# A change to a kernel

A Trainium2 kernel in raw Bass. Each change is traced through the code before it is run; then its result is given, and at the end why.

## The inputs

From the reference program:

~~~python
kernel_name = 'mk_hybrid_d1_jaxref_r8_308b24'
~~~

The reference program's inputs, by name, type and shape:

~~~text
L0_attn_a_x: float32 [4, 1024, 128]
L0_attn_a_w_qkv: float32 [128, 384]
L0_attn_a_w_proj: float32 [128, 128]
L0_attn_b_wq: float32 [128, 128]
L0_attn_b_bq: float32 [128]
L0_attn_b_wk: float32 [128, 128]
L0_attn_b_bk: float32 [128]
L0_attn_b_wv: float32 [128, 128]
L0_attn_b_bv: float32 [128]
L0_attn_b_wo: float32 [128, 128]
L0_attn_b_bo: float32 [128]
L0_attn_b_rot_cos: float32 [512, 4]
L0_attn_b_rot_sin: float32 [512, 4]
L0_ffn_router_w: float32 [8, 128]
L0_ffn_w1_all: float32 [8, 128, 128]
L0_ffn_w2_all: float32 [8, 128, 128]
~~~

## The kernel

This version passes the check below. Parts that the changes do not touch are left out, as marked.

~~~python
from contextlib import ExitStack
import numpy as np
import concourse.bass as bass
from concourse import mybir
F32 = mybir.dt.float32
BF16 = mybir.dt.bfloat16
U32 = mybir.dt.uint32
ALU = mybir.AluOpType
ACT = mybir.ActivationFunctionType
AX = mybir.AxisListType
P = 128
BATCH, T, C = 4, 1024, 128
HEADS = 16
D = C // HEADS
TOKENS = BATCH * T
TILES = TOKENS // P
CHUNK = 512
CT = CHUNK // P
CHUNKS = TOKENS // CHUNK
EXPERTS = 8
EPS = 1e-5
SCALE = float(np.float32(D) ** np.float32(-0.5))
PARTS = 3
PRODUCTS = PARTS * PARTS * D
MROW = 96
KROWS = MROW + PARTS
QUAD = 4
QUADS = HEADS // QUAD
KB = T // P
HT = T // HEADS
VW = D + 1
# ... lines 32 to 37 stand in the diff
def apart(engine, passed):
    engine.sem_inc(passed, 1)
def chunks(engine, steps, ahead=1):
    pairs = (CHUNKS - 1 - ahead) // 2
    steps(0, 0)
    with engine.Fori(0, pairs) as i:
        for k in (1, 2):
            steps(i, k)
    for k in range(2 * pairs + 1, CHUNKS):
        steps(0, k)
def follows(i, k, ahead=1):
    return not isinstance(i, int) or 2 * i + k + ahead < CHUNKS
def tile(X, i, k, u):
    return X[:, bass.ds(i * (2 * CHUNK) + (k * CHUNK + u * C), C)]
def layer_norm(sb, sem, X, xn, normed, transposed, passed, scaled_by_act):
    stats = sb("stats", [P, 2, CT, 6], F32)
    mv = sb("mv", [P, 2, CT, 2], F32)
    std = sb("std", [P, 2, CT], F32)
    rstd = sb("rstd", [P, 2, CT], F32)
    measured = sem("measured")
    merged = sem("merged")
    var_ready = sem("var_ready")
    std_ready = sem("std_ready")
    rstd_ready = sem("rstd_ready")
    centred = sem("centred")
    def take_stats(dve, i, k):
        p = k % 2
        if k >= 2:
            dve.wait_ge(normed, i * (2 * CT) + CT * (k - 1))
        for u in range(CT):
            dve.bn_stats(stats[:, p, u, :], tile(X, i, k, u)).then_inc(measured, 1)
        dve.wait_ge(measured, i * (2 * CT) + CT * (k + 1))
        apart(dve, passed)
        for u in range(CT):
            dve.bn_aggr(mv[:, p, u, :], stats[:, p, u, :]).then_inc(merged, 1)
        dve.wait_ge(merged, i * (2 * CT) + CT * (k + 1))
        dve.tensor_scalar(std[:, p, :], mv[:, p, :, 1], EPS, None, ALU.add).then_inc(var_ready, 1)
    def take_root(act, i, k):
        act.wait_ge(var_ready, i * 2 + (k + 1))
        act.activation(std[:, k % 2, :], std[:, k % 2, :], ACT.Sqrt).then_inc(std_ready, 1)
    def invert(dve, i, k):
        dve.wait_ge(std_ready, i * 2 + (k + 1))
        dve.reciprocal(rstd[:, k % 2, :], std[:, k % 2, :]).then_inc(rstd_ready, 1)
    def centre(pool, i, k):
# ... lines 82 to 85 left out
        x = X[:, bass.ds(i * (2 * CHUNK) + k * CHUNK, CHUNK)].rearrange("p (u c) -> p u c", c=C)
# ... lines 87 to 101 left out
STORES = 16 * 2 * PARTS
def load_quad(sp, Q, K, qk_parts, loaded, causal, b, q):
    for i in range(PARTS):
        for s, buf in enumerate((Q[q], K[q])):
            for j in range(PARTS):
                part = i if s == 0 else j
                row = (PARTS * i + j) * D
                if causal:
                    src = qk_parts[s][part].rearrange("(g d) t -> d g t", d=D)[
                        :, QUAD * q:QUAD * (q + 1), bass.ds(b * T, T)]
                else:
                    src = qk_parts[s][part].rearrange("h (d g) t -> d h (g t)", d=D)[
                        :, bass.ds(b * HEADS + QUAD * q, QUAD), :]
                dst = buf[row:row + D, :].rearrange("p (j t) -> p j t", t=T)
                sp.dma_start(dst, src).then_inc(loaded[q], 16)
def project(nc, outer, name, X, W, V, qk_parts, parts, stored, ident, early, arrivals={}, load_inputs=None,
            before=None, weights_ready=None, after=None):
# ... lines 119 to 122 left out
    with ExitStack() as ctx:
        def sb(n, shape, dt):
            return ctx.enter_context(nc.sbuf_tensor(f"{name}_{n}", shape, dt))
        def psum(n, shape, dt=F32):
            return ctx.enter_context(nc.psum_tensor(f"{name}_{n}", shape, dt))
        def sem(n):
            return outer.enter_context(nc.semaphore(f"{name}_{n}"))
# ... lines 130 to 139 left out
        passed = sem("passed")
        take_stats, take_root, invert, centre, scale = layer_norm(
            sb, sem, X, xn, normed, transposed, passed, True)
# ... lines 143 to 154 left out
        def _(sp):
            if load_inputs is not None:
                load_inputs(sp)
            for p in range(2):
                sp.sem_inc(stored[p], 16)
            def steps(i, k):
                p = k % 2
                sp.wait_ge(part3, i * 4 + (2 * k + 2 + 4))
                for s in range(2):
                    for r in range(PARTS):
# ... lines 165 to 171 left out
                        sp.dma_start(dst, src).then_inc(stored[p], 16)
                if isinstance(i, int) and k == CHUNKS - 3:
                    for c in range(2):
                        sp.wait_ge(stored[c], STORES + 16)
                    early(sp)
            chunks(sp, steps, 2)
        @block.gpsimd
        def _(pool):
# ... lines 180 to 188 left out
            def steps(i, k):
# ... lines 190 to 199 left out
            chunks(pool, steps, 2)
            third_parts(0, CHUNKS - 1)
        @block.scalar
        def _(act):
# ... lines 204 to 217 left out
            def steps(i, k):
# ... lines 219 to 235 left out
            chunks(act, steps, 2)
            second_parts(0, CHUNKS - 1)
        @block.vector
        def _(dve):
# ... lines 240 to 256 left out
            if before is not None:
                before(dve)
            stats_of(0, 1)
            invert(dve, 0, 1)
            def steps(i, k):
# ... lines 262 to 266 left out
                for s in range(2):
# ... lines 268 to 270 left out
                    if rope:
                        half = slice(p * CHUNK, (p + 1) * CHUNK)
                        for w, (to, table) in enumerate(((full, W["cos"]), (turned, W["sin"]))):
# ... lines 274 to 289 left out
            chunks(dve, steps, 2)
            rests(0, CHUNKS - 1)
            if after is not None:
                after(dve)
        @block.tensor
        def _(pe):
            pe.sem_inc(v_ready, 2)
            def transpose(i, k):
                pe.wait_ge(normed, i * (2 * CT) + (CT * k + CT))
                if k:
                    pe.wait_ge(xT_ready, i * 2 + k)
                for u in range(CT):
                    last = pe.transpose(psT[:, flat(u)], xn[:, k % 2, flat(u)], ident)
                last.then_inc(transposed, 1)
            transpose(0, 0)
            if weights_ready is not None:
                pe.wait_ge(*weights_ready)
            def steps(i, k):
                p = k % 2
                pe.wait_ge(xT_ready, i * 2 + (k + 1))
                for w, side in enumerate(sides):
# ... lines 311 to 328 left out
            chunks(pe, steps)
def feed_forward(nc, outer, name, X, W, ident, out_dma):
    with ExitStack() as ctx:
        def sb(n, shape, dt):
            return ctx.enter_context(nc.sbuf_tensor(f"{name}_{n}", shape, dt))
        def psum(n, shape, dt=F32):
            return ctx.enter_context(nc.psum_tensor(f"{name}_{n}", shape, dt))
        def sem(n):
            return outer.enter_context(nc.semaphore(f"{name}_{n}"))
# ... lines 338 to 348 left out
        at = sb("at", [P, CT, 2], F32)
# ... lines 350 to 361 left out
        passed = sem("passed")
        take_stats, take_root, invert, centre, scale = layer_norm(
            sb, sem, X, xn, normed, transposed, passed, False)
# ... lines 365 to 377 left out
        if out_dma is not None:
            @block.sync
            def _(sp):
                def steps(i, k):
                    sp.wait_ge(added, i * (2 * E * CT) + ((k + 1) * E * CT + CT * YS))
                    out_dma(sp, i, k, out_stored)
                chunks(sp, steps)
                sp.wait_ge(out_stored, 32 * CHUNKS)
        @block.gpsimd
        def _(pool):
            centre(pool, 0, 0)
            scale(pool, 0, 0)
            def steps(i, k):
# ... lines 391 to 393 left out
            chunks(pool, steps)
        @block.scalar
        def _(act):
# ... lines 397 to 411 left out
            def steps(i, k):
# ... lines 413 to 425 left out
            chunks(act, steps)
            square(0, E * CHUNKS - 1)
        @block.vector
        def _(dve):
# ... lines 430 to 432 left out
            def find_top(i, k):
# ... lines 434 to 438 left out
                apart(dve, passed)
# ... lines 440 to 446 left out
                dve.tensor_copy(at[:, :, :], top_at[:, :, 0:2]).then_inc(gate_step, 1)
                dve.wait_ge(gate_step, base + 10)
                for c in range(2):
                    dve.tensor_tensor(chosen[:, c, :, :], W["iota"], wide(at[:, :, c]),
                                      ALU.is_equal).then_inc(gate_step, 1)
            def weigh(i, k):
# ... lines 453 to 470 left out
            weigh(0, 0)
            def steps(i, k):
                if follows(i, k):
                    take_stats(dve, i, k + 1)
                if k > 0:
                    weigh(i, k)
                for e in range(E):
# ... lines 478 to 480 left out
                    for u in range(CT):
                        x = tile(X, i, k, u)
# ... lines 483 to 488 left out
            chunks(dve, steps)
        @block.tensor
        def _(pe):
            pe.sem_inc(y_ready, HS)
            def transpose(i, k):
                pe.wait_ge(normed, i * (2 * CT) + (CT * k + CT))
                for u in range(CT):
                    last = pe.transpose(psT[:, flat(u)], xn[:, k % 2, flat(u)], ident)
                last.then_inc(transposed, 1)
            def route(i, k):
                pe.wait_ge(xT_ready, i * 2 + (k + 1))
                for u in range(CT):
                    mm = pe.matmul(psR[:, u * E:(u + 1) * E], xT[:, k % 2, flat(u)], W["router"],
                                   start=True, stop=True)
                mm.then_inc(routed, 1)
            def outputs(i, n):
                pe.wait_ge(hidden_ready, i * (2 * E) + (n + 1 + 2))
                pe.wait_ge(added, i * (2 * E * CT) + (n * CT + CT))
                for u in range(CT):
                    mm = pe.matmul(psY[:, n % YS, flat(u)], hidden[:, n % HS, flat(u)], W["w2"][:, n % E, :],
                                   start=True, stop=True)
                mm.then_inc(y_ready, 1)
            transpose(0, 0)
            route(0, 0)
            def steps(i, k):
                for e in range(E):
                    n = E * k + e
                    pe.wait_ge(relued, i * (2 * E) + (n + 1))
                    pe.matmul(psH[:, n % PH, :], W["w1"][:, e, :], xT[:, k % 2, :], start=True, stop=True
                              ).then_inc(h_ready, 1)
                    if n >= LAG:
                        outputs(i, n - LAG)
                    if e == XT_AT and follows(i, k):
                        transpose(i, k + 1)
                    if e == ROUTE_AT and follows(i, k):
                        route(i, k + 1)
            chunks(pe, steps)
            for n in range(E * CHUNKS - LAG, E * CHUNKS):
                outputs(0, n)
USES = ("max", "turn_max", "turn_out", "turn_batch", "project")
def uses(steps):
    return sum(s[0] in USES for s in steps)
def max_units(causal):
    units = []
    for qt in range(KB):
        keys = P * (qt + 1) if causal else T
        for half in range(-(-keys // CHUNK)):
            n = min(CHUNK, keys - CHUNK * half)
            heads = min(QUAD, CHUNK // n) if n != 3 * P else 1
# ... lines 538 to 569 stand in the diff
                steps.append(("turn_batch", (s - 8) // 2))
            if project and s in (13, 15):
                steps.append(("project", (s - 13) // 2))
            if s == first_half + 9:
                steps.append(("turn_out", 0, 0))
# ... lines 575 to 587 stand in the diff
        self.start = {r: sum(uses(plans[x]) for x in plans if x < r) for r in plans}
    def ready(self, b, r, use):
        return b * self.per_round + (self.base + self.start[r] + use)
    def slot(self, r, use):
        return (self.start[r] + use) % MAX_SLOTS
    def freed(self, b, r, use):
        at = self.start[r] + use
        if at >= MAX_SLOTS:
            return b * self.per_round + (self.base + at + 1 - MAX_SLOTS)
        return b * self.per_round + self.base if self.base else None
def attend(nc, outer, name, causal, X, V, Q, K, qk_parts, stored, loaded, w_out, bias_out, ident, ident_bf, mask, x_dram, max_dram):
    with ExitStack() as ctx:
        def sb(n, shape, dt):
            return ctx.enter_context(nc.sbuf_tensor(f"{name}_{n}", shape, dt))
        def psum(n, shape, dt=F32):
            return ctx.enter_context(nc.psum_tensor(f"{name}_{n}", shape, dt))
        def sem(n):
            return outer.enter_context(nc.semaphore(f"{name}_{n}"))
# ... lines 606 to 615 stand in the diff
        out_nT = sb("out_nT", [P, 2, CHUNK], F32)
        psA = psum("psA", [P, MAX_SLOTS, CHUNK])
        psB = psum("psB", [P, SCORE_SLOTS, CHUNK])
        psO = psum("psO", [P, CHUNK])
        NLOAD = 2 * PARTS * PARTS
        set_up = sem("set_up")
        values_ready = sem("values_ready")
        a_ready = sem("a_ready")
        a_free = sem("a_free")
        b_ready = sem("b_ready")
        exp_done = sem("exp_done")
        masked = sem("masked")
        c_done = sem("c_done")
        out_copied = sem("out_copied")
        neg_ready = sem("neg_ready")
        max_step = sem("max_step")
        MAX_STEPS = 4
        rows_stored = sem("rows_stored")
        rows_loaded = sem("rows_loaded")
        inverted = sem("inverted")
        x_stored = sem("x_stored")
        x_loaded = sem("x_loaded")
# ... lines 638 to 652 stand in the diff
        middle = Round(round_plans, uses(first_plan), PER_ROUND)
        end = Round(last_plans, uses(first_plan), PER_ROUND)
        def rounds(engine, quad):
            quad(first, 0, 0)
            with engine.Fori(0, BATCH - 1) as b:
                for r in range(1, QUADS + 1):
                    quad(middle, b, r)
            for r in range(1, QUADS + 1):
                quad(end, BATCH - 1, r)
        def exists(rnd, r, by):
            return rnd is not end or r + by < QUADS
        def batch_quad(b, r):
            return b + r // QUADS, r % QUADS
        def span(buf, rows, j, start, n):
            return buf[0:rows, j * T + start:j * T + start + n]
        def behind(h, kb):
            return max(0, P * kb - CHUNK * h) if causal else 0
        block = ctx.enter_context(nc.Block())
        @block.sync
        def _(sp):
            def load(b, q):
                load_quad(sp, Q, K, qk_parts, loaded, causal, b, q)
            load(0, 1)
            if x_dram is not None:
                sp.dma_start(x_dram.rearrange("(t p) c -> p t c", p=P),
                             X[:, :].rearrange("p (t c) -> p t c", c=C)).then_inc(x_stored, 16)
                sp.wait_ge(x_stored, 16)
                for b in range(BATCH):
                    for g in range(2):
                        sp.dma_start(X[g * HT:(g + 1) * HT, b * KB * C:(b + 1) * KB * C]
                                     .rearrange("p (k c) -> p k c", c=C),
                                     x_order(x_dram, b, g)).then_inc(x_loaded, 16)
            def quad(rnd, b, r):
                if rnd.base:
                    sp.wait_ge(a_ready, rnd.ready(b, r, 0))
                if rnd is first:
                    for p in range(2):
                        sp.wait_ge(stored[p], STORES * (CHUNKS // 2) + 16)
                if exists(rnd, r, 2):
                    load(*batch_quad(b, r + 2))
                use = 0
                for step in rnd.plans[r]:
# ... lines 695 to 705 stand in the diff
        def _(pool):
            def copy_values(b, q):
                if causal:
                    src = V[:, bass.ds(b * P, P), :].rearrange("p (k h) w -> p k h w", h=HEADS)[
                        :, :, QUAD * q:QUAD * (q + 1), :]
                    dst = values[:, q % 2].rearrange("p (k j) w -> p k j w", j=QUAD)
                else:
# ... lines 713 to 732 stand in the diff
                if exists(rnd, r, 1):
                    if rnd.base:
                        pool.wait_ge(c_done, b * (QUADS * G) + (r * G + WEIGHT_GROUPS))
                        apart(pool, passed)
                    copy_values(*batch_quad(b, r + 1))
                unit = 0
                for step in rnd.plans[r]:
                    if step[0] == "scores":
                        if causal and step[2] >= 4 * step[1]:
                            pool.wait_ge(exp_done, b * (QUADS * U) + (r * U + unit + 1 + SCORE_SLOTS))
                            apart(pool, passed)
                            w = weights[:, unit % (QUAD * WEIGHT_GROUPS), 0:P]
# ... lines 745 to 752 stand in the diff
                        x = X[:, bass.ds(i * CHUNK, CHUNK)].rearrange("p (t c) -> p t c", c=C)
                        pool.tensor_tensor(x, x, bias_out.unsqueeze(1).broadcast_to([P, CT, C]), ALU.add
                                           ).then_inc(x_biased, 1)
            rounds(pool, quad)
        @block.scalar
        def _(act):
            act.sem_inc(exp_done, SCORE_SLOTS)
            act.sem_inc(out_copied, 1)
            def copy_out(rnd, b, r, h, back):
                act.wait_ge(c_done, b * (QUADS * G) + ((r - back) * G + (G if h else G_HALF) + WEIGHT_GROUPS))
                if rnd.base:
                    act.wait_ge(a_ready, rnd.ready(b, r, 0))
                act.copy(out_T[:, h, :], psO[:, :]).then_inc(out_copied, 1)
            def quad(rnd, b, r):
                unit = 0
                if rnd is end and r == QUADS:
                    copy_out(rnd, b, r, 1, 1)
                for step in rnd.plans[r]:
                    if step[0] != "scores":
                        continue
                    _, h, kb, j = step
                    n = CHUNK - behind(h, kb)
                    act.wait_ge(b_ready, b * (QUADS * U) + (r * U + unit + 1))
                    if j == 0:
                        act.wait_ge(c_done, b * (QUADS * G) + (r * G + unit // QUAD + 1))
                    act.activation(weights[:, unit % (QUAD * WEIGHT_GROUPS), 0:n],
                                   psB[:, unit % SCORE_SLOTS, 0:n], ACT.Exp, scale=SCALE
                                   ).then_inc(exp_done, 1)
                    if unit == QUAD * (G_HALF + 1):
                        copy_out(rnd, b, r, 0, 0)
                    if unit == 0 and rnd.base:
                        copy_out(rnd, b, r, 1, 1)
                    unit += 1
            rounds(act, quad)
        @block.vector
        def _(dve):
            dve.memset(psO[:, :], 0.0).then_inc(set_up, 1)
            dve.memset(maxima[:, :, :, :], NEG).then_inc(set_up, 1)
            dve.wait_ge(set_up, 2)
            def quad(rnd, b, r):
                use = 0
                for step in rnd.plans[r]:
                    kind = step[0]
                    if kind not in USES:
                        continue
                    bank = psA[:, rnd.slot(r, use), :]
                    use += 1
                    dve.wait_ge(a_ready, rnd.ready(b, r, use))
                    if kind == "max":
                        s = (r + step[1]) % 2
                        j, heads, qt, half, n, _ = units[step[2]]
                        dve.tensor_reduce(
# ... lines 805 to 817 stand in the diff
                        y = bank.rearrange("p (t j w) -> p t j w", t=CT, j=QUAD)
                        dve.reciprocal(inverse[:, h, :, :], y[:, :, :, D]).then_inc(inverted, 1)
                        dve.wait_ge(inverted, b * (2 * QUADS) + (2 * (r - back) + h + 1))
                        dve.tensor_tensor(
                            out_n[:, CT * h:CT * (h + 1), q * QUAD * D:(q + 1) * QUAD * D]
                            .rearrange("p t (j d) -> p t j d", d=D),
                            y[:, :, :, 0:D], inverse[:, h, :, :].unsqueeze(3).broadcast_to([P, CT, QUAD, D]),
                            ALU.mult).then_inc(a_free, 1)
                    elif kind == "turn_batch":
                        dve.tensor_copy(out_nT[:, step[1], :], bank).then_inc(a_free, 1)
                    elif kind == "project":
                        if x_dram is not None:
                            dve.wait_ge(x_biased, TOKENS // CHUNK)
                        x = X[:, bass.ds(b * T + step[1] * CHUNK, CHUNK)]
                        dve.tensor_tensor(x, x, bank, ALU.add).then_inc(a_free, 1)
            rounds(dve, quad)
        @block.tensor
        def _(pe):
            pe.sem_inc(c_done, WEIGHT_GROUPS)
            pe.wait_ge(set_up, 2)
            def quad(rnd, b, r):
                use = unit = group = diag = 0
                turned = {}
                for step in rnd.plans[r]:
                    kind = step[0]
                    if kind in USES:
                        if rnd.freed(b, r, use) is not None:
                            pe.wait_ge(a_free, rnd.freed(b, r, use))
                        bank = psA[:, rnd.slot(r, use), :]
                        use += 1
                    if kind == "max":
                        _, by, k = step
                        q = (r + by) % QUADS
                        if k == 0:
                            pe.wait_ge(loaded[q], b * (16 * NLOAD) + 16 * NLOAD * ((r + by) // QUADS + 1))
                        j, heads, qt, half, n, diagonal = units[k]
                        for jj in range(heads):
                            to = bank[:, jj * n:(jj + 1) * n]
                            mm = pe.matmul(to, span(Q[q], MROW, j + jj, P * qt, P),
                                           span(K[q], MROW, j + jj, CHUNK * half, n), start=True, stop=not diagonal)
                            if diagonal:
# ... lines 859 to 867 stand in the diff
                        pe.wait_ge(out_copied, b * (2 * QUADS) + (2 * (r - back) + h + 2))
                        for u in range(CT):
                            mm = pe.transpose(bank[:, flat(u)], out_T[:, h, flat(u)], ident)
                        mm.then_inc(a_ready, 1)
                        out_use = use
                    elif kind == "turn_batch":
                        if step[1] == 0:
                            pe.wait_ge(a_free, rnd.ready(b, r, out_use))
                        for u in range(CT):
                            mm = pe.transpose(bank[:, flat(u)], out_n[:, CT * step[1] + u, :], ident)
                        mm.then_inc(a_ready, 1)
                        turned[step[1]] = use
                    elif kind == "project":
                        pe.wait_ge(a_free, rnd.ready(b, r, turned[step[1]]))
                        for u in range(CT):
                            mm = pe.matmul(bank[:, flat(u)], out_nT[:, step[1], flat(u)], w_out,
                                           start=True, stop=True)
                        mm.then_inc(a_ready, 1)
# ... lines 886 to 893 stand in the diff
                                  span(Q[q], KROWS, j, CHUNK * h + n0, CHUNK - n0),
                                  start=True, stop=True).then_inc(b_ready, 1)
                        unit += 1
                    elif kind == "weigh":
                        _, h, kb = step
                        n0 = behind(h, kb)
                        pe.wait_ge(exp_done, b * (QUADS * U) + (r * U + QUAD * (group + 1) + SCORE_SLOTS))
                        if causal and kb >= 4 * h:
                            diag += QUAD
                            pe.wait_ge(masked, b * (QUADS * DIAG) + (r * DIAG + diag))
                        if group == 0:
                            pe.wait_ge(values_ready, b * QUADS + (r + 1))
                        if kb == 0:
                            pe.wait_ge(out_copied, b * (2 * QUADS) + (2 * r + h + 1))
                        last_kb = 4 * h + 3 if causal else KB - 1
                        for j in range(QUAD):
                            mm = pe.matmul(psO[32 * j:32 * j + VW, n0:CHUNK],
                                           values[:, r % 2, QUAD * kb + j if causal else KB * j + kb, :],
                                           weights[:, (QUAD * group + j) % (QUAD * WEIGHT_GROUPS), 0:CHUNK - n0],
                                           start=(kb == 0), stop=(kb == last_kb))
                        mm.then_inc(c_done, 1)
                        group += 1
            rounds(pe, quad)
def x_order(dram, b, g):
    return dram.rearrange("(b t k g) c -> b g t k c", b=BATCH, t=HT, k=KB)[b, g]
def layer(nc, x, w_qkv, w_proj, wq_t, bq, wk_t, bk, wv_t, bv, wo_t, bo, rot_cos, rot_sin, router_t, w1, w2,
# ... lines 920 to 926 stand in the diff
            return ctx.enter_context(nc.sbuf_tensor(n, shape, dt))
        def sem(n):
            return ctx.enter_context(nc.semaphore(n))
        X = sb("X", [P, TILES * C])
        V = sb("V", [P, TILES * HEADS, VW])
        ident = sb("ident", [P, P])
        ident_bf = sb("ident_bf", [P, P], BF16)
        mask = sb("mask", [P, P])
        mask_bf = sb("mask_bf", [P, P], BF16)
        wqkv = sb("wqkv", [P, 3 * C])
        turned = sb("turned_w", [P, 2, HEADS, D])
        wproj = sb("wproj", [P, C])
        wb = sb("wb", [P, 4, C])
        bv_sb = sb("bv_sb", [P, CHUNK])
        bo_sb = sb("bo_sb", [P, C])
        cols = sb("cols", [P, 4])
        squares = sb("squares", [P, 2])
        gains = sb("gains", [P, 2])
        router = sb("router", [P, EXPERTS])
        w1_sb = sb("w1_sb", [P, EXPERTS, C])
        w2_sb = sb("w2_sb", [P, EXPERTS, C])
        iota_sb = sb("iota_sb", [P, CT * EXPERTS])
        Q = [sb(f"Q{s}", [P, QUAD * T], BF16) for s in range(QUADS)]
        K = [sb(f"K{s}", [P, QUAD * T], BF16) for s in range(QUADS)]
        cos = sb("cos", [P, T])
        sin = sb("sin", [P, T])
        prepared = sem("prepared")
        x_tiles = x.rearrange("b (t p) c -> p (b t) c", p=P)
        def load_x(first, last):
            return (X[:, first * CHUNK:last * CHUNK].rearrange("p (t c) -> p t c", c=C),
                    x_tiles[:, first * CT:last * CT, :])
        def half(to, of, h):
            return to[:, h * CHUNK:(h + 1) * CHUNK], of[:, h * CHUNK:(h + 1) * CHUNK]
        groups = [("x0_loaded", [load_x(0, 1), (ident[:, :], identity)]),
                  ("first_loaded", [(wqkv[:, :], w_qkv), half(cos, rope_cos, 0), half(sin, rope_sin, 0)]),
                  ("second_loaded", [load_x(1, 2), half(cos, rope_cos, 1), half(sin, rope_sin, 1)]),
                  ("x_loaded", [load_x(2, CHUNKS)]),
                  ("rest_loaded", [
                      (mask[:, :], causal_mask), (cols[:, 0:1], bq), (cols[:, 1:2], bk), (cols[:, 2:3], rot_cos),
                      (cols[:, 3:4], rot_sin), (wproj[:, :], w_proj), (router[:, :], router_t),
                      (w1_sb[:, :, :], w1.rearrange("e c d -> c e d")), (w2_sb[:, :, :], w2.rearrange("e d c -> d e c")),
                      (iota_sb[:, :], iota), (wb[:, 0, :], wq_t), (wb[:, 1, :], wk_t), (wb[:, 2, :], wv_t),
                      (wb[:, 3, :], wo_t), (bv_sb[:, :], bv), (bo_sb[:, :], bo)] + [
                      (buf[PRODUCTS:last, :].bitcast(U32), zeros_ones[0:last - PRODUCTS, :])
                      for bufs, last in ((Q, MROW), (K, KROWS)) for buf in bufs])]
        loaded = [(sem(n), loads) for n, loads in groups]
        arrived = [(signal, 16 * len(loads)) for signal, loads in loaded]
        def load_inputs(sp):
            for signal, loads in loaded:
                for to, of in loads:
                    sp.dma_start(to, of).then_inc(signal, 16)
# ... lines 978 to 985 left out
        def prepare_rest(dve):
            dve.wait_ge(*arrived[4])
            dve.tensor_copy(ident_bf[:, :], ident[:, :]).then_inc(prepared, 1)
# ... lines 989 to 996 left out
        parts = sb("qk_split", [P, 2, 2, PARTS * CHUNK], BF16)
        def signals(name):
            return ([sem(f"{name}_stored{p}") for p in range(2)], [sem(f"{name}_loaded{q}") for q in range(QUADS)])
        def first_loads(qk, loaded, causal):
            def early(sp):
                load_quad(sp, Q, K, qk, loaded, causal, 0, 0)
            return early
        stored_a, loaded_a = signals("a")
        stored_b, loaded_b = signals("b")
        project(nc, ctx, "pa", X, {
# ... lines 1007 to 1011 left out
        attend(nc, ctx, "aa", True, X, V, Q, K, qk_a, stored_a, loaded_a, wproj[:, :], None, ident[:, :],
               ident_bf[:, :], mask_bf[:, :], None, max_dram)
        feed_forward(nc, ctx, "fa", X, experts, ident[:, :], None)
        project(nc, ctx, "pb", X, {
# ... lines 1016 to 1018 left out
        attend(nc, ctx, "ab", False, X, V, Q, K, qk_b, stored_b, loaded_b, wb[:, 3, :], bo_sb[:, :], ident[:, :],
               ident_bf[:, :], mask_bf[:, :], x_dram, max_dram)
        def store(sp, i, k, signal):
            p = k % 2
            for g in range(2):
                rows = out.rearrange("b (t k g) c -> g t b k c", t=HT, k=KB)[g][
                    :, bass.ds(i + k // 2, 1), CT * p:CT * p + CT, :]
                sp.dma_start(rows, X[g * HT:(g + 1) * HT, bass.ds(i * T + k * CHUNK, CHUNK)]
                             .rearrange("p (o k c) -> p o k c", o=1, c=C)).then_inc(signal, 16)
        feed_forward(nc, ctx, "fb", X, experts, ident[:, :], store)
def kernel(**inputs):
# ... lines 1030 to 1043 left out
    arrays = {
# ... lines 1045 to 1065 left out
        "zeros_ones": np.repeat(np.array([0] * (MROW - PRODUCTS) + [0x3F803F80] * PARTS, dtype=np.uint32)[:, None],
# ... lines 1067 to 1071 left out
    args = [nc.dram_tensor(f"in_{n}", v.shape, mybir.dt.from_np(v.dtype), kind="ExternalInput").ap()
            for n, v in arrays.items()]
    out = nc.dram_tensor("out", (BATCH, T, C), F32, kind="ExternalOutput").ap()
# ... lines 1075 to 1077 left out
~~~

## The check

Each version is built for the chip and then run in the instruction-level simulator with its race detector on. The run must end, and the outputs must be finite and agree with the reference within bounds. A version can fail by a data race, a semaphore race, a deadlock, NaN or inf, wrong values, a read of memory that it has not written, or a refusal by the build. The simulator fills memory that was never written with NaN and refuses most reads of bytes that still belong to an earlier tile.

## Change 1, to the kernel above

~~~diff
--- before.py
+++ after.py
@@ -32,6 +32,9 @@
 NEG = -1.0e30
 SCORE_SLOTS = 4
 WEIGHT_GROUPS = 2
+EARLY = {True: 32, False: 8}
+OPENING = {True: 0.0, False: 0.36}
+LEAD = {True: 0.34, False: 0.0}
 MAX_SLOTS = 3
 def flat(n):
     return slice(n * C, (n + 1) * C)
@@ -538,32 +541,62 @@
             for j in range(0, QUAD, heads):
                 units.append((j, heads, qt, half, n, causal and CHUNK * half + n == keys))
     return units
-def quad_steps(causal, previous, project, ahead):
-    lead = 0.34 if causal else 0.22
+def half_ends(causal):
+    units = max_units(causal)
+    return [sum(u[2] < CT for u in units) - 1, len(units) - 1]
+def early_units(causal):
+    return min(half_ends(causal)[0] + 1 + EARLY[causal], len(max_units(causal)))
+def shares(units):
+    at = [0]
+    for u in units:
+        at.append(at[-1] + u[1] * u[4] + 40)
+    return [x / at[-1] for x in at]
+def quad_steps(causal, opening, previous, project, following):
+    lead = LEAD[causal]
     lag = 6 if causal else 4
     groups = [(h, kb) for h in range(2) for kb in range(4 * (h + 1) if causal else KB)]
     first_half = QUAD * sum(h == 0 for h, _ in groups)
+    total = QUAD * len(groups)
     costs = [CHUNK - (max(0, P * kb - CHUNK * h) if causal else 0) for h, kb in groups]
+    done = [sum(costs[s // QUAD] for s in range(n + 1)) / (QUAD * sum(costs)) for n in range(total)]
     units = max_units(causal)
-    at = [0.0]
-    for u in units:
-        at.append(at[-1] + u[1] * u[4] + 40)
-    at = [x / at[-1] for x in at]
-    steps, done, turn_at = [], 0.0, None
-    following = [(1, k, at[k] - lead) for k in range(len(units))] + [(2, k, at[k] + 1 - lead) for k in range(len(units))]
-    following = [f for f in following if f[0] <= ahead and 0 <= f[2] < 1]
+    ends = half_ends(causal)
+    at = shares(units)
+    def step_at(part):
+        return next(s for s in range(total) if done[s] > part + 1e-9)
+    maxima = {s: [] for s in range(total)}
+    turns = {}
+    def put(by, k, part):
+        s = step_at(part)
+        maxima[s].append(("max", by, k))
+        if k in ends:
+            at_step = s + lag
+            if at_step < total:
+                turns[at_step] = ("turn_max", by, ends.index(k))
+    own = 0.0
+    if opening:
+        own = OPENING[causal]
+        first, start = ends[0] + 1, early_units(causal)
+        for k in range(start, len(units)):
+            put(0, k, own * (at[k] - at[first]) / (1 - at[first]))
+    for k in range(len(units)):
+        part = at[k] - lead
+        if part >= 0 and following >= 1:
+            put(1, k, own + (1 - own) * part)
+        if part < 0 and following >= 2:
+            put(2, k, 1 + part)
+        if k in ends:
+            by, s = (1, step_at(1 + part)) if part < 0 else (0, step_at(part))
+            if s + lag >= total and by <= following and (by or not opening):
+                turns[s + lag - total] = ("turn_max", by, ends.index(k))
+    steps = []
     for g, (h, kb) in enumerate(groups):
         for j in range(QUAD):
             s = QUAD * g + j
             steps.append(("scores", h, kb, j))
-            done += costs[g] / (QUAD * sum(costs))
-            while following and following[0][2] < done - 1e-9:
-                by, k, _ = following.pop(0)
-                steps.append(("max", by, k))
-                if by == 1 and k == len(units) - 1:
-                    turn_at = s + lag
-            if s == turn_at:
-                steps.append(("turn_max", 1))
+            steps += maxima[s]
+            if s in turns:
+                steps.append(turns[s])
             if previous and s == 4:
                 steps.append(("turn_out", 1, 1))
             if project and s in (8, 10):
@@ -575,13 +608,19 @@
         if g >= 1:
             steps.append(("weigh",) + groups[g - 1])
     steps.append(("weigh",) + groups[-1])
-    assert not following and (turn_at is None or turn_at < QUAD * len(groups))
     return steps
 def first_steps(causal):
-    steps = [("max", 0, k) for k in range(len(max_units(causal)))]
-    started = {s[2] for s in quad_steps(causal, False, False, 1) if s[0] == "max" and s[1] == 1}
-    early = [("max", 1, k) for k in range(len(max_units(causal))) if k not in started]
-    return steps + early[:4] + [("turn_max", 0)] + early[4:]
+    units = max_units(causal)
+    ends = half_ends(causal)
+    first = ends[0] + 1
+    own = [("max", 0, k) for k in range(early_units(causal))]
+    ahead = [("max", 1, k) for k, part in enumerate(shares(units)[:-1]) if part < LEAD[causal]]
+    steps = own[:first + 4] + [("turn_max", 0, 0)] + own[first + 4:]
+    if ("max", 0, ends[1]) in own:
+        steps += ahead[:4] + [("turn_max", 0, 1)] + ahead[4:]
+    if ("turn_max", 1, 0) not in quad_steps(causal, True, False, False, 2):
+        steps.append(("turn_max", 1, 0))
+    return steps
 class Round:
     def __init__(self, plans, base, per_round):
         self.plans, self.base, self.per_round = plans, base, per_round
@@ -606,10 +645,12 @@
         values = sb("values", [P, 2, KB * QUAD, VW], F32)
         weights = sb("weights", [P, QUAD * WEIGHT_GROUPS, CHUNK], F32)
         maxima = sb("maxima", [P, 2, QUAD * KB, 2], F32)
-        neg_max = sb("neg_max", [P, 2, QUAD * KB], F32)
-        max_rest = sb("max_rest", [P, 2, QUAD * KB], F32)
-        max_parts = sb("max_parts", [P, 2, PARTS, QUAD * KB], BF16)
-        max_rows = sb("max_rows", [P, 2, P], BF16)
+        QM = QUAD * CT
+        M = PARTS * QM
+        neg_max = sb("neg_max", [P, 2, 2, QM], F32)
+        max_rest = sb("max_rest", [P, 2, 2, QM], F32)
+        max_parts = sb("max_parts", [P, 2, 2, PARTS, QM], BF16)
+        max_rows = sb("max_rows", [P, 2, 2, P], BF16)
         out_T = sb("out_T", [P, 2, CHUNK], F32)
         inverse = sb("inverse", [P, 2, CT, QUAD], F32)
         out_n = sb("out_n", [P, KB, C], F32)
@@ -638,15 +679,16 @@
         x_biased = sem("x_biased")
         passed = sem("passed")
         units = max_units(causal)
-        groups = [s for s in quad_steps(causal, False, False, 0) if s[0] == "weigh"]
+        ends = half_ends(causal)
+        groups = [s for s in quad_steps(causal, False, False, False, 0) if s[0] == "weigh"]
         G = len(groups)
         U = QUAD * G
         G_HALF = sum(s[1] == 0 for s in groups)
         DIAG = QUAD * KB
         assert U % (QUAD * WEIGHT_GROUPS) == 0 and U % SCORE_SLOTS == 0
-        first_plan = first_steps(causal) + quad_steps(causal, False, False, 2)
-        round_plans = {r: quad_steps(causal, True, r == QUADS, 2) for r in range(1, QUADS + 1)}
-        last_plans = {r: quad_steps(causal, True, False, min(2, QUADS - 1 - r)) for r in range(1, QUADS)}
+        first_plan = first_steps(causal) + quad_steps(causal, True, False, False, 2)
+        round_plans = {r: quad_steps(causal, False, True, r == QUADS, 2) for r in range(1, QUADS + 1)}
+        last_plans = {r: quad_steps(causal, False, True, False, min(2, QUADS - 1 - r)) for r in range(1, QUADS)}
         last_plans[QUADS] = [("turn_out", 1, 1), ("turn_batch", 0), ("turn_batch", 1), ("project", 0), ("project", 1)]
         PER_ROUND = sum(uses(x) for x in round_plans.values())
         first = Round({0: first_plan}, 0, 0)
@@ -695,11 +737,17 @@
                     use += step[0] in USES
                     if step[0] == "turn_max":
                         sp.wait_ge(a_free, rnd.ready(b, r, use))
-                        q = (r + step[1]) % QUADS
-                        sp.dma_start(max_dram[q].rearrange("r q p -> (r q) p"),
-                                     max_rows[0:PARTS * QUAD * KB, q % 2, :]).then_inc(rows_stored, 16)
-                        sp.wait_ge(rows_stored, b * (16 * QUADS) + 16 * (r + step[1] + 1))
-                        sp.dma_start(Q[q][MROW:KROWS, :], max_dram[q].rearrange("r q p -> r (q p)")
+                        _, by, g = step
+                        q = (r + by) % QUADS
+                        n = 2 * (r + by) + g
+                        sp.dma_start(max_dram[q, g].rearrange("r m p -> (r m) p"), max_rows[0:M, q % 2, g, :]
+                                     ).then_inc(rows_stored, 16)
+                        sp.wait_ge(rows_stored, b * (32 * QUADS) + 16 * (n + 1))
+                        apart(sp, passed)
+                        if n:
+                            sp.wait_ge(rows_loaded, b * (32 * QUADS) + 16 * n)
+                        sp.dma_start(Q[q][MROW:KROWS, :].rearrange("r (j g x) -> r g j x", g=2, x=CHUNK)[:, g],
+                                     max_dram[q, g].rearrange("r (j t) p -> r j (t p)", t=CT)
                                      ).then_inc(rows_loaded, 16)
             rounds(sp, quad)
         @block.gpsimd
@@ -713,20 +761,20 @@
                     src = V[:, bass.ds(b * P + q * (QUAD * KB), QUAD * KB), :]
                     dst = values[:, q % 2]
                 pool.tensor_copy(dst, src).then_inc(values_ready, 1)
-            def split_maxima(b, r):
+            def split_maxima(b, r, g):
                 s = r % 2
-                before = MAX_STEPS * r
-                pool.wait_ge(neg_ready, b * QUADS + (r + 1))
+                before = MAX_STEPS * (2 * r + g)
+                pool.wait_ge(neg_ready, b * (2 * QUADS) + (2 * r + g + 1))
                 apart(pool, passed)
-                pool.tensor_copy(max_parts[:, s, 0, :], neg_max[:, s, :]).then_inc(max_step, 1)
-                pool.wait_ge(max_step, b * (MAX_STEPS * QUADS) + (before + 1))
-                pool.tensor_tensor(max_rest[:, s, :], neg_max[:, s, :], max_parts[:, s, 0, :],
+                pool.tensor_copy(max_parts[:, s, g, 0, :], neg_max[:, s, g, :]).then_inc(max_step, 1)
+                pool.wait_ge(max_step, b * (2 * MAX_STEPS * QUADS) + (before + 1))
+                pool.tensor_tensor(max_rest[:, s, g, :], neg_max[:, s, g, :], max_parts[:, s, g, 0, :],
                                    ALU.subtract).then_inc(max_step, 1)
-                pool.wait_ge(max_step, b * (MAX_STEPS * QUADS) + (before + 2))
+                pool.wait_ge(max_step, b * (2 * MAX_STEPS * QUADS) + (before + 2))
                 apart(pool, passed)
-                pool.tensor_copy(max_parts[:, s, 1, :], max_rest[:, s, :]).then_inc(max_step, 1)
-                pool.wait_ge(max_step, b * (MAX_STEPS * QUADS) + (before + 3))
-                pool.tensor_tensor(max_parts[:, s, 2, :], max_rest[:, s, :], max_parts[:, s, 1, :],
+                pool.tensor_copy(max_parts[:, s, g, 1, :], max_rest[:, s, g, :]).then_inc(max_step, 1)
+                pool.wait_ge(max_step, b * (2 * MAX_STEPS * QUADS) + (before + 3))
+                pool.tensor_tensor(max_parts[:, s, g, 2, :], max_rest[:, s, g, :], max_parts[:, s, g, 1, :],
                                    ALU.subtract).then_inc(max_step, 1)
             copy_values(0, 0)
             def quad(rnd, b, r):
@@ -745,8 +793,8 @@
                             pool.affine_select(out=w, in_=w, pattern=[[1, P]], compare_op=ALU.is_ge,
                                                fill=0.0, base=0, channel_multiplier=-1).then_inc(masked, 1)
                         unit += 1
-                    if step[0] == "max" and step[2] == len(units) - 1:
-                        split_maxima(b, r + step[1])
+                    if step[0] == "max" and step[2] in ends:
+                        split_maxima(b, r + step[1], ends.index(step[2]))
                 if rnd is first and x_dram is not None:
                     pool.wait_ge(x_loaded, 16 * 2 * BATCH)
                     with pool.Fori(0, TOKENS // CHUNK) as i:
@@ -805,13 +853,16 @@
                             maxima[:, s].rearrange("p (j t) h -> p j t h", t=KB)[:, j:j + heads, qt, half:half + 1],
                             bank[:, 0:heads * n].rearrange("p (j n) -> p j n", n=n), AX.X, ALU.max
                         ).then_inc(a_free, 1)
-                        if step[2] == len(units) - 1:
+                        if step[2] in ends:
+                            g = ends.index(step[2])
                             dve.wait_ge(a_free, rnd.ready(b, r, use))
-                            dve.tensor_reduce(neg_max[:, s, :], maxima[:, s, :, :], AX.X, ALU.max, negate=True
-                                              ).then_inc(neg_ready, 1)
+                            dve.tensor_reduce(
+                                neg_max[:, s, g, :].rearrange("p (j t) -> p j t", t=CT),
+                                maxima[:, s].rearrange("p (j g t) h -> p g j t h", g=2, t=CT)[:, g],
+                                AX.X, ALU.max, negate=True).then_inc(neg_ready, 1)
                     elif kind == "turn_max":
-                        dve.tensor_copy(max_rows[0:PARTS * QUAD * KB, (r + step[1]) % 2, :],
-                                        bank[0:PARTS * QUAD * KB, 0:P // 2].bitcast(BF16)).then_inc(a_free, 1)
+                        dve.tensor_copy(max_rows[0:M, (r + step[1]) % 2, step[2], :],
+                                        bank[0:M, 0:P // 2].bitcast(BF16)).then_inc(a_free, 1)
                     elif kind == "turn_out":
                         _, h, back = step
                         q = (r - back) % QUADS
@@ -859,9 +910,11 @@
                                 mm = pe.matmul(to[:, n - P:n], ident_bf, mask, start=False, stop=True)
                         mm.then_inc(a_ready, 1)
                     elif kind == "turn_max":
-                        pe.wait_ge(max_step, b * (MAX_STEPS * QUADS) + MAX_STEPS * (r + step[1] + 1))
-                        pe.transpose(bank[:, 0:P // 2].bitcast(BF16)[0:PARTS * QUAD * KB, :],
-                                     max_parts[:, (r + step[1]) % 2].rearrange("p r m -> p (r m)"), ident_bf
+                        _, by, g = step
+                        pe.wait_ge(max_step, b * (2 * MAX_STEPS * QUADS) + MAX_STEPS * (2 * (r + by) + g + 1))
+                        apart(pe, passed)
+                        pe.transpose(bank[:, 0:P // 2].bitcast(BF16)[0:M, :],
+                                     max_parts[:, (r + by) % 2, g].rearrange("p r m -> p (r m)"), ident_bf
                                      ).then_inc(a_ready, 1)
                     elif kind == "turn_out":
                         _, h, back = step
@@ -886,8 +939,8 @@
                     elif kind == "scores":
                         _, h, kb, j = step
                         q = r % QUADS
-                        if unit == 0:
-                            pe.wait_ge(rows_loaded, b * (16 * QUADS) + 16 * (r + 1))
+                        if unit in (0, QUAD * G_HALF):
+                            pe.wait_ge(rows_loaded, b * (32 * QUADS) + 16 * (2 * r + h + 1))
                         n0 = behind(h, kb)
                         pe.wait_ge(exp_done, b * (QUADS * U) + (r * U + unit + 1))
                         pe.matmul(psB[:, unit % SCORE_SLOTS, 0:CHUNK - n0], span(K[q], KROWS, j, P * kb, P),
@@ -920,7 +973,7 @@
           rope_cos, rope_sin, identity, causal_mask, zeros_ones, iota, out):
     qk_a = [nc.dram_tensor(f"{n}_parts_a", (PARTS, C, TOKENS), BF16, kind="Internal").ap() for n in "qk"]
     qk_b = [nc.dram_tensor(f"{n}_parts_b", (PARTS, BATCH * HEADS, C, HT), BF16, kind="Internal").ap() for n in "qk"]
-    max_dram = nc.dram_tensor("max_rows_dram", (QUADS, PARTS, QUAD * KB, P), BF16, kind="Internal").ap()
+    max_dram = nc.dram_tensor("max_rows_dram", (QUADS, 2, PARTS, QUAD * CT, P), BF16, kind="Internal").ap()
     x_dram = nc.dram_tensor("x_dram", (TOKENS, C), F32, kind="Internal").ap()
     with ExitStack() as ctx:
         def sb(n, shape, dt=F32):
~~~

### Trace

1. The diff by hunk.
- Constants EARLY, OPENING and LEAD.
- `quad_steps` now places "max" by part and emits `turn_max` per half; `first_steps` is rebuilt.
- Buffers: neg_max, max_rest, max_parts and max_rows gain a half axis g, with QM=16 and M=48.
- Plans: an `opening` argument is added.
- sync: row stores and loads per half, with `rows_loaded` at 32 per quad.
- pool: `split_maxima` per half. vector: negation per half, and the copy of M rows. tensor: transpose per half, and the `rows_loaded` wait at units 0 and QUAD*G_HALF.
- `max_dram` has shape (4,2,3,16,128).

2. Units, causal. For qt 0..7, keys are 128(qt+1).
- qt0: n=128, heads 4, 1 unit. qt1: n=256, heads 2, 2 units. qt2: n=384, heads 1, 4 units. qt3: n=512, 4 units. That makes 11, so ends[0]=10.
- qt4: half 0 gives 4 and half 1 (n=128) gives 1, so 5. qt5: 4+2=6. qt6: 4+4=8. qt7: 8. That makes 27, total 38, ends=[10,37].
- `early_units` is min(11+32,38)=38.
- Non-causal: 8 units per qt, 64 in all; ends=[31,63]; early is 40.

3. Causal shares. Unit costs are heads*n+40.
- qt0: 552. qt1: 2*552=1104. qt2: 4*424=1696. qt3: 4*552=2208. The first half is 5560.
- qt4: 4*552+168=2376. qt5: 2208+2*296=2800. (A half-1 unit at qt5 has n=256, heads=2, cost 552, so qt5 is 2208+1104=3312; at qt4 the half-1 unit has n=128, heads=4, cost 552, so qt4 is 2760.) qt6: 2208+1696=3904. qt7: 4416.
- Total is 5560+2760+3312+3904+4416=19952. LEAD 0.34 is 6784. at[11]=5560 and at[13]=6664 are below it; at[14]=7216 is above. So k=0..13 have part<0 and are two ahead; k≥14 are one ahead.

4. Causal steady plan.
- G is 4+8=12 and total is 48. Costs: h=0 gives 512,384,256,128; h=1 gives kb0..4 at 512, then 384,256,128. The sum is 1280+3328=4608.
- k=10 has at=(5560-552)/19952=0.251, part=-0.089, so by=2 at 0.911. `done` in h=1: after group 8 (kb4) it is (1280+2560)/4608=0.833, and kb5 adds 0.0833 in 4 steps, so 0.9167 at s=39. `step_at(0.911)`=39, and 39+6=45<48 gives turns[45]=("turn_max",2,0).
- k=37: part=0.972-0.34=0.632. `done` after kb1 of h=1 is 2304/4608=0.5 and after kb2 is 0.611. kb3 adds 0.0278 a step, so s=28 at 0.639. turns[34]=("turn_max",1,1). The s+lag>=total clause does not fire. No key collides.

5. Turn order within a causal quad r: (1,1) at 34, then (2,0) at 45.
- n on sync is 2(r+1)+1=2r+3, then 2(r+2)=2r+4. The next quad gives 2r+5, so the order is consecutive.
- Opening: the first steps carry turns (0,0) and (0,1), n=0,1. `("turn_max",1,0)` must then be n=2.
- In `quad_steps(True, opening, ..)` own=0 and start=38, so no own units. k=10 has part<0, by=1, `step_at(1+part)`=39, 45>=48 false. It is absent from that plan, so `first_steps` appends it. Round 0 then gives n=3 (1,1) and n=4 (2,0).
- The ahead list is k=0..13, which includes k=10. The test `part<LEAD` agrees with part-lead<0.

6. Non-causal steady plan. LEAD is 0, so every part>=0 and all are by=1.
- G=16, total 64, costs uniform, at[k]=k/64, done[n]=(n+1)/64.
- `step_at(31/64)`: done[s]>31/64+1e-9 gives s=31, if the float quotients agree; x/at[-1] of integers 552k over 35328 equals k/64 exactly. So s=31, turns[35]=(1,0). k=63: s=63, 67>=64. There part=0.984, by=0, s=63, `by<=following` and not opening, so turns[3]=("turn_max",0,1).
- n: quad r emits 2r+1 at s=3, then 2(r+1) at s=35. Consecutive.

7. Non-causal opening: own=0.36, start=40, first=32.
- Own k=40..63 are put at 0.36*(k-32)/32. k=63 gives 0.34875, `done`=22.32/64, s=22. turns[26]=("turn_max",0,1).
- The following quad: k=31 at 0.36+0.64*0.484=0.67, s=42, turns[46]=(1,0). k=63 at 0.99, s=63, 67 overflows; (by or not opening) is false, so nothing.
- `first_steps`: own 0..39, with turn (0,0) inserted after 36. `("max",0,63)` is not in own. (1,0) is in the plan. Turns are 0, 1, 2, then r=1 gives n=3.

8. Does the second-half row load precede the scores needing it? Non-causal h=1 begins at unit 32 (G_HALF=8, QUAD*8), h=1 value 2r+2. The (0,1) turn is at s=26 or s=3, before 32. PE can reach unit 32 only if sync completes, and sync waits on DVE's copy use, already issued. Unit 0 needs 16*(2r+1), from turn (1,0) at 35 of the prior quad. Causal: unit 0 needs n=2r, turned at s=45 two quads earlier; unit 16 needs 2r+1, turned at s=34 in the prior quad. At r=0 both come in `first_steps`. No cycle here.

9. Are the waits exact? `rows_loaded` at unit 0 is 16*(2r+1), while in the causal case later loads may already have run; a ≥ wait over one DMA stream. Can partial increments of two loads mix? Sync waits `rows_loaded` ≥16n before issuing load n, so only one is in flight. `rows_stored` likewise is waited for in full.

10. Loop arithmetic. b ranges over 0..2, r over 1..4; per b, 8 turns, 32*QUADS=128=16*8. End rounds use b=3.
- End, causal: following=min(2,3-r). r=1: 2, r=2: 1, r=3: 0. r=1 emits n=5,6 and r=2 emits n=7. r=2's by=2 is dropped; 7 is the last. Good.
- End, non-causal: r=1 gives (0,1) n=3 and (1,0) n=4; r=2 n=5,6; r=3 has following=0 and by=0<=0, so (0,1) n=7. Its max k=63 was done in r=2. Good.

11. Buffer reuse. Does the load into Q[q] rows 96..98, half g, meet readers?
- Causal, load for quad r+2 (q=(r+2)%4): the earlier reader is quad r-2, whose scores are behind `rnd.ready` of the present quad through a_free. Maxima matmuls read rows 0..95 only.
- The one-half write has columns j*1024+g*512+x. Scores of h read columns CHUNK*h+n0, the matching half.
- The initial ones in rows 96..98 belong to K; the whole Q tail past row 72 is zeroed up to MROW=96. Q rows 96..98 are written by the loads before KROWS reads.

12. Reuse of max_dram[q,g]: four quads apart, with a completed load in between. max_rows[q%2,g]: DVE's copy for quad r+2 overwrites what store n read. Does anything order DVE after the store?
- Causal: turn (2,0) in quad r writes slot r%2, g=0, last stored as turn (2,0) of quad r-2. Scores unit 0 of quad r waited `rows_loaded` for 2r, that is the load following that store; PE's a_ready then reaches DVE.
- Slot g=1: turn (1,1) at quad r writes (r+1)%2; its previous use is quad r-1's data, n=2r-1, waited at unit 16 of quad r-1. Ordered.
- Non-causal (0,1) at r: previous is quad r-2, waited. (1,0) at r: previous is r-1, waited at its unit 0.

13. Reuse of neg_max, max_parts and maxima.
- DVE writes neg_max[s,g] for quad r+2 (causal, k=10). Pool read it for quad r, whose max_step reached PE's turn and then a_ready. Program order on DVE puts the copy of that turn earlier. Ordered.
- Pool writes max_parts after neg_ready, which follows DVE's turn copy, which follows PE's transpose. Ordered.
- Maxima: causal k=11..13 for quad r+2 write maxima[s] with qt=4 in the same slot as quad r. The neg for quad r's half 1 (k=37) ran in quad r-1. Units at k=0..13 of r+2 follow it. DVE same-engine WAR: the negation signals neg_ready, the pool splits, and PE's turn and a_ready return to DVE before the next round. Fine.
- Are maxima of quad r+1, half 1, and r+2 in separate parities? Yes.

14. Non-causal, k=63 of quad r+1 runs at s=63 of quad r, and its neg reads qt 4..7 of the slot. Quad r+2's k=0.. uses the other slot. In quad r+2, k=32 onward writes the first's slot much later. Closed.

15. Pool order. `split_maxima` needs neg_ready from DVE, and pool meets masks and splits in plan order. Opening causal: `first_steps` maxes, then (1,10) in ahead; pool's split occurs before scores. PE's turn (1,0) comes after. MAX_STEPS count: 4*(2r+g+1), splits in order 2r+g: causal (0,0),(0,1),(1,0) in `first_steps`, then (1,1),(2,0). `ahead` begins with k=0, following own k=37. Correct.
- max_step is awaited by both pool and PE; each step is waited by pool itself, except the final one before the next split. The next split's copy itself waits only for neg_ready; could max_step≥before+1 hold with the prior split's last pool op outstanding? The value `before+1` counts the earlier 4 and one more, so it needs all five.
- For PE's wait at 4(n+1): can the count be overtaken by a later split's increments standing in? Ops of one pool queue are waited through step 3; step 4 is followed by the next split's copy. That copy waits for neg_ready, which here comes behind PE's turn and its wait for step 4; and the Trainium skill (PSUM page) says GpSimdE's queue is strict FIFO. The earlier code had the same shape between quads.

16. Does DVE's neg precede the maxima it reads? It waits a_free at `ready(use)` of the current unit, all earlier ones included. The view `(j g t) h -> p g j t h` indexed [:, g] is [P,4,4,2], reducing h to [P,4,4]. Causal half 0: column 1 of maxima for qt<4 stays NEG. Operands of at most four dims.

17. The row load: source `r (j t) p -> r j (t p)` is (3,4,512), destination [:, g] is [3,4,512]; shapes agree. The max_rows row index is r*16+m with m=j*4+t. The order agrees with columns j*T+g*512+t*128+p.

18. PSUM slots. psA 3, psB 4, psO 1: 8 banks, unchanged. turn_out at s=first_half+9: 25 causal, 41 non-causal; project 8,10; turn_batch. `Round.start` and `uses` count from the plans; does MAX_SLOTS=3 require quad use counts to align across the loop?
- `slot` takes (start+use)%3 while a_free uses base+at. Slot is base-free; `freed` for at<3 waits for the whole base, so any modulus works.
- That applies at each r=1 of a loop trip.

19. Deadlock over waits inside a quad. PE turn at lag: causal (1,1) at s=34, its max at s=28; DVE and pool must finish. Pool at s=28's split has masks before it: it waits exp_done for diagonal units ≤28, which PE scores already issued and ACT runs. ACT's wait on c_done for group unit//QUAD+1 refers to weigh groups two earlier. DVE does not wait on pool. Closed.
- Sync: `load(b,r+2)` into Q[(r+2)%4] is issued at quad start. In causal, quad r's by=2 maxima wait `loaded`. Rows 96..98 are not covered by it. PE waits `loaded` only at k==0, for by=2, by=1 or, in `first_steps`, by=0. In non-causal, by=1 k=0 is at s=0, loaded(r+1) issued in quad r-1. `first` has `load(0,1)` issued up front, and `first_steps` causal needs only q=1 besides q=0, which `early` loads.

20. Weighing up. Schedules, counts and parities agree at the first, middle and last rounds. The riskiest new access is the half-row DMA into Q[q] with scores reading the other half; the `rows_loaded` waits at units 0 and QUAD*G_HALF close it. A pass is the likelier forecast, with a residual chance of a race.

Verdict before the run: it passes the check (chance of passing: 80 in 100).

### Result

The version passed the check.

## Why change 1 passed

A near version deadlocked:

~~~text
DeadlockException: Deadlock detected!
simulate(): machine quiescent with 6 timeline(s) still parked — deadlock:
  Core 0: SP waits for an instruction of its own.
  The program has branches, so an instruction said to be still to come may never run.
  Core 0: SP is stuck at I-982 (EventSemaphore, just before kernel.py:747): aa_rows_stored (Sem148) is 48 and must be >= 64. SP I-986 (DMACopy, kernel.py:741) would add 16, but comes 2 instructions after this wait, on the same engine; 11 more instructions would add to it.
[cut]
~~~

From that version to this one:

~~~diff
--- before.py
+++ after.py
@@ -618,6 +618,8 @@
     steps = own[:first + 4] + [("turn_max", 0, 0)] + own[first + 4:]
     if ("max", 0, ends[1]) in own:
-        return steps + ahead[:4] + [("turn_max", 0, 1)] + ahead[4:]
-    return steps + ahead
+        steps += ahead[:4] + [("turn_max", 0, 1)] + ahead[4:]
+    if ("turn_max", 1, 0) not in quad_steps(causal, True, False, False, 2):
+        steps.append(("turn_max", 1, 0))
+    return steps
 class Round:
     def __init__(self, plans, base, per_round):
~~~

The fragile place is the first turn of quad 1 (n=2) in the causal attention, because `sync` numbers row stores absolutely. It computes `n = 2 * (r + by) + g` and then waits for `16 * (n + 1)` on `rows_stored`. Every n must therefore occur once, in order, across the plans. That rule comes from the code.

A steady causal quad emits `("turn_max", 1, 1)` at s=34 and `("turn_max", 2, 0)` at s=45, so n=2 must come from before or within round 0. With `LEAD` at 0.34, unit 10 has a negative part. The opening plan then puts it at `by=2` only, and its maxima for quad 1 are in `ahead`. `first_steps` supplies the missing turn with `if ("turn_max", 1, 0) not in quad_steps(causal, True, False, False, 2):`. The turns then run n=0, 1, 2, 3, 4. The non-causal opening plan already has the turn at s=46, so nothing is added there.

The near version lacks that append. Its stores run n=0, 1, 3. The third store brings `aa_rows_stored` to 48, while n=3 requires 64. The next store, I-986, stands behind that wait on the same engine, exactly as the message says. In this version the third store is n=2 and the fourth meets 64. The end rounds finish at n=7 for both kinds.

On a chip. No chip run of this version is shown, and a pass in the simulator leaves that open.

The trace in hindsight. The forecast was right. Step 5 decided it: it found `("turn_max",1,0)` absent from the causal opening plan and appended as n=2. Steps 6, 7 and 10 carried the count through the other plans.

Step 19 is false in "DVE does not wait on pool". The code has `dve.wait_ge(x_biased, TOKENS // CHUNK)`, and pool increments `x_biased` eight times. No cycle follows, since pool does this in the first round and the only waits are in later `project` steps.

Step 18 misplaces a step with "project 8,10". The lines under `if project and s in (8, 10):` append `turn_batch`, and `project` is appended at s 13 and 15. The use counts do not depend on this.

The pass settles, in the simulator only, the doubts over slot reuse in steps 12 and 13 and the pool ordering in step 15. Step 20 named the half-row DMA as riskiest, while the near run shows that the turn sequence was the place that broke.

To carry over. When a change splits a step whose semaphore target is computed from an absolute index, list the indices emitted by the opening, steady and end plans, for each mode, and check that none is skipped at the joins.
